# A change to a kernel

A Trainium2 kernel in raw Bass. Each change is traced through the code before it is run; then its result is given, and at the end why.

## The inputs

The reference program's inputs, by name, type and shape:

~~~text
x: float32 [32, 128, 128]
ctx_2048: float32 [32, 128, 256]
mask_BxS2_fk1: float32 [32, 128]
L0_xattn_W_src: float32 [256, 256]
L0_xattn_b_src: float32 [256]
L0_xattn_W_tgt: float32 [128, 128]
L0_xattn_b_tgt: float32 [128]
L0_xattn_W_out: float32 [128, 256]
L0_xattn_b_out: float32 [128]
L0_ffn_gate_w: float32 [8, 128]
L0_ffn_gate_b: float32 [8]
L0_ffn_w0: float32 [8, 256, 128]
L0_ffn_b0: float32 [8, 256]
L0_ffn_w1: float32 [8, 256, 128]
L0_ffn_b1: float32 [8, 256]
L0_ffn_w2: float32 [8, 128, 256]
L0_ffn_b2: float32 [8, 128]
~~~

## The kernel

This version passes the check below. Parts that the changes do not touch are left out, as marked.

~~~python
from contextlib import ExitStack
import concourse.bass as bass
from concourse import mybir
F32 = mybir.dt.float32
BF16 = mybir.dt.bfloat16
I32 = mybir.dt.int32
ALU = mybir.AluOpType
ACT = mybir.ActivationFunctionType
AX_X = mybir.AxisListType.X
P = 128
B, T, D, DS = 32, 128, 128, 256
HEADS, HD = 8, 16
HALF = HEADS // 2
E, H, TOPK = 8, 256, 2
EPS = 1e-5
FAR = -1.0e30
GROUPS = ((0, 19), (19, 13))
GB = max(size for _, size in GROUPS)
GTILES = [size * T * TOPK // P + E - 1 for _, size in GROUPS]
GT = max(GTILES)
TILES = sum(GTILES)
RC = D + 2
NOWHERE = 1 << 20
U = 4
R = 8
ROUTE = 20
SEND = ROUTE + 6
COMBINE = 7
AHEAD = 6
TURNS_SENT = -(-(TOPK * GROUPS[1][1] - AHEAD) // R)
assert GTILES[0] < (COMBINE - 1) * R and COMBINE * R + 2 + GROUPS[0][1] <= TILES
assert ROUTE % U == 0 and ROUTE - 2 >= GROUPS[0][1] - 1 and ROUTE + 7 < B
PAIRS = [(lo, min(lo + 2, GROUPS[0][1])) for lo in range(0, GROUPS[0][1], 2)]
SUMS = 4
LAST = [(lo, min(lo + 4, B)) for lo in range(GROUPS[1][0], B, 4)]
X_PIECES = (0, 2, 8, 16, B)
MASK_PIECES = (0, U, 3 * U, B)
WK, WV, WQ, WO, WG = 0, 2 * D, 4 * D, 5 * D, 7 * D
W_COLS = 7 * D + E
X0, XB0, X2 = 0, H, H + H // P
XB2 = X2 + 2 * D
X1 = XB2 + D // 2
XB1, X_COLS = X1 + H, X1 + H + H // P
C_IDENT, C_TRI, C_PATT, C_SEL = 0, P, 2 * P, 2 * P + HALF
C_REV, C_TILE = C_SEL + HEADS, C_SEL + HEADS + E
C_COLS = C_TILE + GT
BV, BO = 0, D
BIASES = 2 + E
def need(engine, sem, count):
    if not isinstance(count, int) or count > 0:
        engine.wait_ge(sem, count)
def live(b):
    return not isinstance(b, int) or 0 <= b < B
def stand(engine, waits_over):
    engine.sem_inc(waits_over, 1)
def upto(count):
    return min(count, B) if isinstance(count, int) else count
def build(nc, x, ctxT, w_attn, cols, mask, mask_row, gate_b, biases, w02, w1, consts, ids, out):
    with ExitStack() as stack:
        def sb(name, shape, dt=F32):
            return stack.enter_context(nc.sbuf_tensor(name, shape, dt))
        def sem(name):
            return stack.enter_context(nc.semaphore(name))
        xres = sb("xres", [P, B, D])
        rows = sb("rows", [P, B, TOPK, RC])
        ctx = sb("ctx", [P, 4, 2, T])
        wat = sb("wat", [P, W_COLS])
        ew = sb("ew", [P, E * X_COLS])
        bias3 = sb("bias3", [P, 2 * D], BF16)
        bias_f = sb("bias_f", [BIASES, D])
# ... lines 71 to 78 left out
        con = sb("con", [P, C_COLS])
        idsb = sb("idsb", [P, B * TOPK], I32)
        ident_b = sb("ident_b", [P, P], BF16)
        tri_b = sb("tri_b", [P, P], BF16)
        ones_b = sb("ones_b", [P, P], BF16)
        sel_b = sb("sel_b", [P, HEADS, P], BF16)
        onesf = sb("onesf", [P, E * GB])
        mhalf = sb("mhalf", [P, 1])
        warm = sb("warm", [P, 1])
# ... lines 88 to 113 left out
        logits = sb("logits", [P, B, E])
        top = sb("top", [P, 2, GB])
        first = sb("first", [P, 2, GB])
        eqs = sb("eqs", [P, GB, E])
        hot = sb("hot", [P, 2, GB, E])
        lower = sb("lower", [P, GB, E])
        gap = sb("gap", [P, GB])
        gexp = sb("gexp", [P, GB])
        gden = sb("gden", [P, GB])
        picked = sb("picked", [P, E * GB])
        running = sb("running", [P, E * GB])
        rowsum = sb("rowsum", [P, E])
        rowsum_b = sb("rowsum_b", [P, E], BF16)
        rowinc = sb("rowinc", [P, E])
        counts = sb("counts", [P, 2 * E])
        place = sb("place", [P, E])
        cnt_i = sb("cnt_i", [P, E], I32)
        tiles_f = sb("tiles_f", [P, E])
        tiles_inc = sb("tiles_inc", [P, E])
        posn = sb("posn", [P, E * GB])
        prod = sb("prod", [P, GB, E])
        dest_f = sb("dest_f", [P, 2, GB])
        dest_i = sb("dest_i", [P, 2, B], I32)
        tcmp = sb("tcmp", [P, GT, E])
        texp = sb("texp", [P, GT])
        tile_column = sb("tile_column", [P, TILES], I32)
        xs = sb("xs", [P, R, RC])
        exT = sb("exT", [P, 2, P])
        wbuf = sb("wbuf", [P, 4, X_COLS])
        silu = sb("silu", [P, 2, 2, P])
        hidT = sb("hidT", [P, 2, 2, P])
        ys = sb("ys", [P, R, D])
        yb = sb("yb", [P, SUMS, 2, TOPK * D])
        sorted_rows = nc.dram_tensor("sorted_rows", (TILES * P, RC), F32, kind="Internal").ap()
        expert_out = nc.dram_tensor("expert_out", (B * T * TOPK, D), F32, kind="Internal").ap()
        bank = [stack.enter_context(nc.psum_tensor(f"bank{i}", [P, 512], F32)) for i in range(8)]
        BK_XT, BK_KQ, BK_MAX, BK_SC, BK_PV, BK_TAIL = 0, 1, 2, 4, 6, 7
# ... lines 151 to 155 left out
        ld_mask = [sem(f"ld_mask{i}") for i in range(3)]
        ld_ew = sem("ld_ew")
        ld_ctx = [sem(f"ld_ctx{i}") for i in range(4)]
        blanked = sem("blanked")
        filled_later = sem("filled_later")
        bias_rows, bias_rows_e = sem("bias_rows"), sem("bias_rows_experts")
        waits_over = sem("waits_over")
        filled, filled_half = sem("gpsimd_filled"), sem("vector_filled")
# ... lines 164 to 179 left out
        act_kq, act_rows = sem("act_kq_bf16"), sem("act_rows")
        route = sem("route_step")
        gap_ready, gexp_ready = sem("gap_ready"), sem("gexp_ready")
        counts_in, counted, counts_read, routed = (sem(k) for k in ("counts_in", "counted", "counts_read", "routed"))
        sent = [sem(f"rows_sent{g}") for g in range(len(GROUPS))]
        ld_xs = [sem(f"ld_tile{i}") for i in range(R)]
        y_sent = [sem(f"y_sent{i}") for i in range(R)]
        pe_T, pe_H1, pe_H0, pe_Y = (sem(f"pe_{k}") for k in ("tile_transposed", "hidden1", "hidden0", "y"))
        act_exT, act_silu, act_y = (sem(f"act_{k}") for k in ("exT", "silu", "y"))
        dve_hid, dve_w = sem("dve_hid"), sem("dve_w")
# ... lines 190 to 194 left out
        def landing(lo, hi):
            at = GROUPS[1][0] * TOPK * RC
            flat = rows[:].rearrange("p b k c -> p (b k c)")[:, at:at + GROUPS[1][1] * TOPK * D]
            return flat.rearrange("p (b c) -> p b c", c=TOPK * D)[:, lo - GROUPS[1][0]:hi - GROUPS[1][0], :]
        def expert(engine, i):
            return engine.value_load(tile_column[0:1, bass.ds(i, 1)], min_val=0, max_val=(E - 1) * X_COLS)
        def loop_steps(engine, step, lo, hi):
            with engine.Fori(lo // U, hi // U) as q:
                base = engine.snap(q * U)
                for u in range(U):
                    step(base + u, u)
        def run_attention(engine, step, after=None):
            for n in range(-4, U):
                step(n, n % U)
                if after:
                    after(n)
            loop_steps(engine, step, U, ROUTE)
            for n in range(ROUTE, B + 3):
                step(n, n % U)
                if after:
                    after(n)
        @block.sync
        def _(sp):
            def load_x(i):
                lo, hi = X_PIECES[i:i + 2]
                sp.dma_start(xres[:, lo:hi, :], x[lo:hi].rearrange("b t d -> t b d")).then_inc(ld_x[i], 16)
            def load_mask(i):
                lo, hi = (b * T for b in MASK_PIECES[i:i + 2])
                sp.dma_start(maskr[:, lo:hi], mask_row[lo:hi].partition_broadcast(P)).then_inc(ld_mask[i], 16)
            load_x(0)
            sp.dma_start(wat[:], w_attn).then_inc(ld_w, 16)
            def step(n, u):
                b = n + 4
                if live(b):
                    need(sp, pe_c, b - 3)
                    sp.dma_start(ctx[:, u], ctxT[bass.ds(b, 1)].rearrange("b p c s -> p (b c) s")).then_inc(
                        ld_ctx[u], 16)
            for n in range(-4, 0):
# ... lines 233 to 255 left out
            for k in range(3):
                sp.dma_start(experts[k:k + 1, :, XB2:X1].bitcast(BF16), bias_p[2:BIASES, k, :]).then_inc(
                    bias_rows_e, 16)
            sp.dma_start(experts[:, :, X0:XB2], w02).then_inc(ld_ew, 16)
            sp.dma_start(experts[:, :, X1:X_COLS], w1).then_inc(ld_ew, 16)
            loop_steps(sp, step, 4, B - 4)
            def load_tile(i, r, q):
                need(sp, y_sent[r], 16 * q)
                sp.dma_start(xs[:, r, :], sorted_rows[bass.ds(i * P, P), :]).then_inc(ld_xs[r], 16)
            pairs = expert_out.rearrange("(b t k) d -> b t (k d)", b=B, k=TOPK)
            def load_pair(m):
                need(sp, dve_out, m - SUMS + 1)
                lo, hi = PAIRS[m]
                sp.dma_start(yb[:, m % SUMS, 0:hi - lo, :], pairs[lo:hi].rearrange("b t c -> t b c")).then_inc(
                    ld_yb[m % SUMS], 16)
            def load_tiles(lo, hi, combining=False):
                i = lo
                while i < hi:
# ... lines 274 to 278 left out
                    else:
# ... lines 280 to 282 left out
                        i = hi // R * R
            sp.wait_ge(sent[0], 16 * TOPK * GROUPS[0][1])
            sp.wait_ge(blanked, 16)
            for i in range(R):
                load_tile(i, i, 0)
            load_tiles(R, GTILES[0])
            sp.wait_ge(sent[1], 16 * TOPK * GROUPS[1][1])
            load_tiles(GTILES[0], COMBINE * R)
            for r in range(R):
# ... lines 292 to 298 left out
        def _(act):
            def load_mask(i):
                lo, hi = (b * T for b in MASK_PIECES[i:i + 2])
                act.dma_start(maskr[:, lo:hi], mask_row[lo:hi].partition_broadcast(P)).then_inc(ld_mask[i], 16)
# ... lines 303 to 308 left out
            def step(n, u):
                if live(n):
                    p = u % 2
                    for half, (scored, done) in enumerate(((pe_f0, act_exp0), (pe_f1, act_exp1))):
# ... lines 313 to 315 left out
                        nc.scalar.activation(
                            attn[:, p, HALF * half:HALF * half + HALF, :],
                            bank[BK_SC + half][:].rearrange("p (h t) -> p h t", h=HALF), ACT.Exp,
                            bias=keyb[:, bass.ds(n, 1)], scale=HD ** -0.5).then_inc(done, 1)
                        if half == 0:
                            transposed(n, u)
# ... lines 322 to 328 left out
                if live(n + 1):
# ... lines 330 to 333 left out
                    nc.scalar.activation(vaug[:, p, :, 0:HD],
                                         bank[BK_PV][:, 0:D].rearrange("p (h d) -> p h d", h=HEADS),
                                         ACT.Identity, scale=colsb[:, bass.ds(n + 3, 1)]).then_inc(act_v, 1)
                if live(n - 2):
                    p = u % 2
# ... lines 339 to 353 left out
            def transposed(n, u):
                if live(n + 2):
                    r = (u + 2) % 4
                    need(act, pe_a, n + 3)
                    need(act, pe_i, n - 1)
                    nc.scalar.copy(xnT[:, r, :], bank[BK_XT][:, 0:T]).then_inc(act_xnT, 1)
                if live(n - 2):
                    p = u % 2
                    need(act, pe_j, n - 1)
                    need(act, pe_k, n - 3)
                    nc.scalar.copy(x2T[:, p, :], bank[BK_TAIL][:, 0:T]).then_inc(act_x2T, 1)
            def weigh(g):
                act.wait_ge(gap_ready, g + 1)
                size = GROUPS[g][1]
                nc.scalar.activation(gexp[:, 0:size], gap[:, 0:size], ACT.Exp).then_inc(gexp_ready, 1)
            def after(n):
                if n == -1:
                    act.wait_ge(keyb_ready, 1)
                if n == U - 1:
                    act.dma_start(sorted_rows.rearrange("(i p) c -> p i c", p=P),
                                  blank[:].rearrange("p (i c) -> p i c", i=1).to_broadcast([P, TILES, RC])).then_inc(
                                      blanked, 16)
                if n == ROUTE + 2:
                    weigh(0)
            run_attention(act, step, after)
            def tile_T(i, p):
                need(act, pe_T, i + 1)
                need(act, pe_H0, i - 1)
                nc.scalar.copy(exT[:, p, :], bank[(BK_XT, BK_TAIL)[p]][:, 0:P]).then_inc(act_exT, 1)
            def tile_silu(i, p, w):
                need(act, pe_H1, i + 1)
                need(act, dve_hid, i - 1)
                for c in range(2):
                    last = nc.scalar.activation(silu[:, p, c, :], bank[BK_MAX + p][:, c * P:c * P + P], ACT.Silu,
                                                bias=wbuf[:, w, XB1 + c:XB1 + c + 1])
                last.then_inc(act_silu, 1)
            def tile_y(i, r, q):
                need(act, pe_Y, i + 1)
                need(act, y_sent[r], 16 * q)
                nc.scalar.activation(ys[:, r, :], bank[(BK_KQ, BK_PV)[r % 2]][:, 0:D], ACT.Identity,
                                     scale=xs[:, r, D + 1:D + 2]).then_inc(act_y, 1)
            def tile_step(i, r, q, qy):
                static = isinstance(i, int)
                if not static or i < TILES:
                    tile_silu(i, r % 2, r % 4)
                if not static or i >= 1:
                    tile_y(i - 1, (r - 1) % R, qy)
                if not static or i + 2 < TILES:
                    tile_T(i + 2, r % 2)
            def store(lo, hi):
                act.dma_start(out[lo:hi].rearrange("b t d -> t b d"), xres[:, lo:hi, :]).then_inc(st_out, 16)
# ... lines 405 to 426 left out
        def _(pool):
# ... lines 428 to 431 left out
            def after(n):
                if n == -4:
                    pool.wait_ge(ld_con, 16)
                    pool.wait_ge(ld_mask[0], 16)
                if n == 0:
                    pool.wait_ge(ld_mask[1], 16)
                if n == U - 1:
                    pool.wait_ge(ld_mask[2], 16)
            def rstd(done, v, agg, mv, ve, rs, c, r):
                need(pool, agg, c)
                stand(pool, waits_over)
                nc.gpsimd.tensor_scalar(ve[:, r:r + 1], mv[:, r, 1:2], EPS, None, ALU.add).then_inc(v, 1)
                need(pool, v, c)
                nc.gpsimd.tensor_tensor(rs[:, r:r + 1], ve[:, r:r + 1], mhalf[:], ALU.pow).then_inc(done, 1)
            patt = con[:, C_PATT:C_PATT + HALF].rearrange("p (j o) -> p j o", o=1).to_broadcast([P, HALF, T])
            def step(n, u):
# ... lines 448 to 450 left out
                if live(n + 3):
                    need(pool, dve_q, n + 2)
                    stand(pool, waits_over)
                    mrow = maskr[:, bass.ds((n + 3) * T, T)].rearrange("p (o t) -> p o t", o=1)
                    nc.gpsimd.tensor_tensor(headmask[:, (u + 1) % 2], mrow.to_broadcast([P, HALF, T]), patt,
                                            ALU.mult).then_inc(pool_hm, 1)
                if live(n - 1):
                    need(pool, dve_x2n, n - 4)
                    rstd(pool_rs2, pool_v2, dve_agg2, mv2, ve2, rs2, n, (u - 1) % 4)
            def send(g, b, k):
                nc.gpsimd.indirect_dma_start(
                    out=sorted_rows,
                    out_offset=bass.IndirectOffsetOnAxis(ap=dest_i[:, k, b:b + 1], axis=0),
                    in_=rows[:, b, k, :], in_offset=None,
                    bounds_check=TILES * P - 1, oob_is_err=False).then_inc(sent[g], 16)
            for n in range(-4, U):
                step(n, n % U)
                after(n)
                if n == -4:
                    nc.gpsimd.memset(experts[:, :, XB2:X1], 0.0).then_inc(filled_later, 1)
                    nc.gpsimd.memset(onesf[:], 1.0).then_inc(filled_later, 1)
                    nc.gpsimd.memset(blank[:], 0.0).then_inc(filled_later, 1)
                    pool.wait_ge(filled_later, 3)
                    nc.gpsimd.memset(blank[:, D:D + 1].bitcast(I32), NOWHERE).then_inc(filled_later, 1)
            loop_steps(pool, step, U, ROUTE)
            for n in range(ROUTE, SEND):
                step(n, n % U)
            waiting = [(b, k) for b in range(GROUPS[0][1]) for k in range(TOPK)]
            def send_some(count):
                for b, k in waiting[:count]:
                    send(0, b, k)
                del waiting[:count]
            pool.wait_ge(blanked, 16)
            pool.wait_ge(routed, 1)
            pool.wait_ge(act_rows, GROUPS[0][1])
            for n in range(SEND, B + 3):
                send_some(2 if live(n + 3) else 2)
                step(n, n % U)
                send_some(3 if live(n + 3) else 3)
            send_some(len(waiting))
            def send_y(i, r):
                need(pool, act_y, i + 1)
                stand(pool, waits_over)
                nc.gpsimd.indirect_dma_start(
                    out=expert_out,
                    out_offset=bass.IndirectOffsetOnAxis(ap=xs[:, r, D:D + 1].bitcast(I32), axis=0),
                    in_=ys[:, r, :], in_offset=None,
                    bounds_check=B * T * TOPK - 1, oob_is_err=False).then_inc(y_sent[r], 16)
            waiting = [(b, k) for b in range(GROUPS[1][0], B) for k in range(TOPK)]
            pool.wait_ge(act_rows, B)
            pool.wait_ge(routed, 2)
            for b, k in waiting[:AHEAD]:
                send(1, b, k)
            for i in range(TURNS_SENT * R):
                send_y(i, i % R)
                for b, k in waiting[AHEAD + i:AHEAD + i + 1]:
                    send(1, b, k)
            with pool.Fori(TURNS_SENT, TILES // R) as q:
                base = pool.snap(q * R)
                for r in range(R):
                    send_y(base + r, r)
            for i in range(TILES // R * R, TILES):
                send_y(i, i % R)
        @block.vector
        def _(dve):
            nc.vector.memset(kb[:, 0].bitcast(F32), 0.0).then_inc(filled_half, 1)
            def prepare():
                dve.wait_ge(ld_bias, 32)
                nc.vector.tensor_scalar(maskb[:], maskn[:], 0.0, FAR, ALU.is_equal, ALU.mult).then_inc(masked, 1)
                nc.vector.tensor_copy(bias_p[:, 0, :], bias_f[:]).then_inc(bias_split, 1)
                dve.wait_ge(bias_split, 1)
                nc.vector.tensor_tensor(bias_r[:, 0, :], bias_f[:], bias_p[:, 0, :], ALU.subtract).then_inc(bias_split, 1)
                dve.wait_ge(bias_split, 2)
                nc.vector.tensor_copy(bias_p[:, 1, :], bias_r[:, 0, :]).then_inc(bias_split, 1)
                dve.wait_ge(bias_split, 3)
                nc.vector.tensor_tensor(bias_r[:, 1, :], bias_r[:, 0, :], bias_p[:, 1, :], ALU.subtract).then_inc(
                    bias_split, 1)
                dve.wait_ge(bias_split, 4)
                nc.vector.tensor_copy(bias_p[:, 2, :], bias_r[:, 1, :]).then_inc(bias_split, 1)
                dve.wait_ge(ld_cols, 16)
                nc.vector.tensor_scalar(keyb[:], colsb[:, 2:2 + B], 0.0, FAR, ALU.is_equal, ALU.mult).then_inc(
                    keyb_ready, 1)
                dve.wait_ge(ld_con, 16)
                nc.vector.tensor_copy(ident_b[:], con[:, C_IDENT:C_IDENT + P]).then_inc(idents_ready, 1)
            def batch(b):
                return xres[:, bass.ds(b, 1), :].rearrange("p b d -> p (b d)")
            def stats(b, v, bn, st):
                stand(dve, waits_over)
                nc.vector.bn_stats(st[:, v % 2, :], batch(b)).then_inc(bn, 1)
            def aggregate(b, v, bn, agg, st, mv, used):
                need(dve, bn, b + 1)
                need(dve, used, b - 3)
                stand(dve, waits_over)
                nc.vector.bn_aggr(mv[:, v, :], st[:, v % 2, :]).then_inc(agg, 1)
            def step(n, u):
# ... lines 546 to 549 left out
                if live(n + 3):
                    need(dve, pool_rs1, n + 4)
                    need(dve, pe_a, n + 2)
                    nc.vector.tensor_scalar(xn[:, p1, :], batch(n + 3), mv1[:, s3, 0:1], rs1[:, s3:s3 + 1],
                                            ALU.subtract, ALU.mult).then_inc(dve_xn, 1)
                if live(n + 4):
                    stats(n + 4, s4, dve_bn1, st1)
                if isinstance(n, int):
                    between(n, 0)
                if live(n - 2):
                    need(dve, pe_k, n - 1)
                    nc.vector.tensor_tensor(logits[:, bass.ds(n - 2, 1), :].rearrange("p b e -> p (b e)"),
                                            bank[BK_TAIL][:, 0:E], gbias[:], ALU.add).then_inc(dve_logit, 1)
                if live(n + 1):
                    for half, scored in enumerate((pe_d0, pe_d1)):
# ... lines 565 to 575 left out
                if live(n - 1):
                    need(dve, pe_i, n)
                    nc.vector.tensor_tensor(batch(n - 1), bank[BK_TAIL][:, 0:D], batch(n - 1), ALU.add).then_inc(
                        dve_x1, 1)
                if live(n + 1):
                    need(dve, dve_mh, n + 2)
                    nc.vector.tensor_tensor(parts[:, :, 1, :], nm, parts[:, :, 0, :], ALU.subtract).then_inc(dve_mneg, 1)
                if live(n - 1):
                    need(dve, dve_x1, n)
# ... lines 585 to 591 left out
                if live(n + 2):
# ... lines 593 to 595 left out
                    for half in range(2):
                        s = slice(64 * half, 64 * half + 64)
                        last = nc.vector.scalar_tensor_tensor(
                            kz[s, p2, half, :], bank[BK_KQ][s, 0:T], colsb[s, 0:1],
                            maskr[s, bass.ds((n + 2) * T, T)], ALU.add, ALU.mult)
                    last.then_inc(dve_k, 1)
                    need(dve, pool_hm, n + 3)
                    q = bank[BK_KQ][:, T:2 * T].rearrange("p (o t) -> p o t", o=1).to_broadcast([P, HALF, T])
                    nc.vector.scalar_tensor_tensor(q4[:, p2], q, colsb[:, 1:2], headmask[:, p2], ALU.add,
                                                   ALU.mult).then_inc(dve_q, 1)
                if live(n - 1):
                    need(dve, pool_rs2, n)
                    need(dve, pe_j, n - 2)
                    need(dve, act_rows, n - 2)
                    nc.vector.tensor_scalar(x2n[:, p1, :], batch(n - 1), mv2[:, s_1, 0:1], rs2[:, s_1:s_1 + 1],
                                            ALU.subtract, ALU.mult).then_inc(dve_x2n, 1)
                if live(n + 2):
                    need(dve, dve_q, n + 3)
                    need(dve, pe_d1, n + 1)
                    nc.vector.tensor_copy(q4b[0:64, 0, p2], q4[0:64, p2]).then_inc(dve_qb, 1)
                if isinstance(n, int):
                    between(n, 1)
                pv = bank[BK_PV][:, 0:HEADS * (HD + 1)].rearrange("p (h d) -> p h d", h=HEADS)
                if live(n):
                    need(dve, pe_g, n + 1)
                    nc.vector.reciprocal(rsum[:, p, :], pv[:, :, HD]).then_inc(dve_rs, 1)
                    need(dve, dve_rs, n + 1)
                    need(dve, pe_h, n - 1)
                    nc.vector.tensor_tensor(upd[:, p, :].rearrange("p (h d) -> p h d", h=HEADS), pv[:, :, 0:HD],
                                            rsum[:, p, :].rearrange("p (h o) -> p h o", o=1).to_broadcast(
                                                [P, HEADS, HD]), ALU.mult).then_inc(dve_upd, 1)
            steps = [0]
            def link(instruction):
                steps[0] += 1
                instruction.then_inc(route, 1)
                dve.wait_ge(route, steps[0])
            def wide(ap, shape, where):
                return ap.rearrange(where, o=1).to_broadcast(shape)
            def of_group(g):
                lo, size = GROUPS[g]
                return slice(lo, lo + size), size
            def one_by_expert(shape):
                return con[:, C_REV:C_REV + E].rearrange("p (o e) -> p o e", o=1).to_broadcast(shape)
            def find(g, k):
                members, size = of_group(g)
                shape = [P, size, E]
                if k == 0:
                    dve.wait_ge(dve_logit, members.stop)
                src = lower[:, 0:size] if k else logits[:, members, :]
                eq, best = eqs[:, 0:size], top[:, k, 0:size]
                link(nc.vector.tensor_reduce(best, src, AX_X, ALU.max))
                link(nc.vector.tensor_tensor(eq, src, wide(best, shape, "p (b o) -> p b o"), ALU.is_equal))
                link(nc.vector.tensor_tensor(eq, eq, one_by_expert(shape), ALU.mult))
            def mark(g, k):
                members, size = of_group(g)
                shape = [P, size, E]
                which = first[:, k, 0:size]
                link(nc.vector.tensor_reduce(which, eqs[:, 0:size], AX_X, ALU.max))
                link(nc.vector.tensor_tensor(hot[:, k, 0:size], wide(which, shape, "p (b o) -> p b o"),
                                             one_by_expert(shape), ALU.is_equal))
                if k == 0:
                    link(nc.vector.scalar_tensor_tensor(lower[:, 0:size], hot[:, 0, 0:size], -3.0e38,
                                                        logits[:, members, :], ALU.mult, ALU.add))
            def tally(g):
                size = of_group(g)[1]
                nc.vector.tensor_tensor(gap[:, 0:size], top[:, 1, 0:size], top[:, 0, 0:size], ALU.subtract).then_inc(
                    gap_ready, 1)
                pk = picked[:, 0:E * size]
                link(nc.vector.tensor_tensor(pk.rearrange("p (e b) -> p b e", e=E), hot[:, 0, 0:size],
                                             hot[:, 1, 0:size], ALU.add))
                link(nc.vector.tensor_reduce(rowsum[:], pk.rearrange("p (e b) -> p e b", e=E), AX_X, ALU.add))
                nc.vector.tensor_copy(rowsum_b[:], rowsum[:]).then_inc(counts_in, 1)
            def number(g):
                size = of_group(g)[1]
                pk, run = picked[:, 0:E * size], running[:, 0:E * size]
                link(nc.vector.tensor_tensor_scan(run, onesf[:, 0:E * size], pk, 0.0, ALU.mult, ALU.add))
                link(nc.vector.tensor_tensor_scan(rowinc[:], onesf[:, 0:E], rowsum[:], 0.0, ALU.mult, ALU.add))
                link(nc.vector.tensor_tensor(run, run, pk, ALU.subtract))
                link(nc.vector.tensor_tensor(rowinc[:], rowinc[:], rowsum[:], ALU.subtract))
            def weights(g):
                members, size = of_group(g)
                dve.wait_ge(gexp_ready, g + 1)
                link(nc.vector.tensor_scalar(gden[:, 0:size], gexp[:, 0:size], 1.0, None, ALU.add))
                weight = rows[:, members, :, D + 1]
                link(nc.vector.reciprocal(weight[:, :, 0], gden[:, 0:size]))
                link(nc.vector.tensor_tensor(weight[:, :, 1], gexp[:, 0:size], weight[:, :, 0], ALU.mult))
            def whole_tiles(g, src):
                dve.wait_ge(counted, g + 1)
                nc.vector.tensor_copy(counts[:], src[:, 0:2 * E]).then_inc(counts_read, 1)
                dve.wait_ge(counts_read, g + 1)
                link(nc.vector.tensor_scalar(cnt_i[:], counts[:, E:2 * E], float(P - 1), None, ALU.add))
                link(nc.vector.tensor_scalar(cnt_i[:], cnt_i[:], P.bit_length() - 1, None, ALU.logical_shift_right))
                link(nc.vector.tensor_copy(tiles_f[:], cnt_i[:]))
                link(nc.vector.tensor_tensor_scan(tiles_inc[:], onesf[:, 0:E], tiles_f[:], 0.0, ALU.mult, ALU.add))
            def places(g):
                size = of_group(g)[1]
                link(nc.vector.tensor_tensor(place[:], tiles_inc[:], tiles_f[:], ALU.subtract))
                link(nc.vector.scalar_tensor_tensor(place[:], place[:], float(P), counts[:, 0:E], ALU.mult, ALU.add))
                link(nc.vector.tensor_tensor(place[:], place[:], rowinc[:], ALU.subtract))
                by_expert = (t[:, 0:E * size].rearrange("p (e b) -> p e b", e=E) for t in (posn, running))
                link(nc.vector.tensor_tensor(*by_expert, wide(place[:], [P, E, size], "p (e o) -> p e o"), ALU.add))
            def pick_rows(g, k):
                size = of_group(g)[1]
                pos = posn[:, 0:E * size].rearrange("p (e b) -> p b e", e=E)
                link(nc.vector.tensor_tensor(prod[:, 0:size], hot[:, k, 0:size], pos, ALU.mult))
                link(nc.vector.tensor_reduce(dest_f[:, k, 0:size], prod[:, 0:size], AX_X, ALU.add))
            def end_rows(g):
                members, size = of_group(g)
                nc.vector.tensor_scalar(dest_i[:, :, members], dest_f[:, :, 0:size], float(sum(GTILES[:g]) * P), None,
                                        ALU.add).then_inc(routed, 1)
            def table(g):
                tiles, first_tile = GTILES[g], sum(GTILES[:g])
                shape = [P, tiles, E]
                link(nc.vector.tensor_tensor(
                    tcmp[:, 0:tiles], tiles_inc[:].rearrange("p (o e) -> p o e", o=1).to_broadcast(shape),
                    wide(con[:, C_TILE:C_TILE + tiles], shape, "p (i o) -> p i o"), ALU.is_le))
                link(nc.vector.tensor_reduce(texp[:, 0:tiles], tcmp[:, 0:tiles], AX_X, ALU.add))
                link(nc.vector.tensor_scalar(tile_column[:, first_tile:first_tile + tiles], texp[:, 0:tiles],
                                             float(E - 1), float(X_COLS), ALU.min, ALU.mult))
            def between(n, late):
                at = (n - ROUTE, late)
                if at == (0, 1):
                    find(0, 0)
                if at == (1, 0):
                    mark(0, 0)
                if at == (1, 1):
                    find(0, 1)
                if at == (2, 0):
                    mark(0, 1)
                if at == (2, 1):
                    tally(0)
                if at == (3, 0):
                    number(0)
                if at == (3, 1):
                    weights(0)
                if at == (4, 0):
                    whole_tiles(0, bank[BK_KQ])
                if at == (4, 1):
                    places(0)
                if at == (5, 0):
                    pick_rows(0, 0)
                if at == (5, 1):
                    pick_rows(0, 1)
                    end_rows(0)
                if at == (6, 1):
                    table(0)
            def after(n):
                if n in (-4, -3):
                    half = n + 4
                    row = 64 - 64 * half
                    dve.wait_ge(filled, 2)
                    nc.vector.memset(q4b[row:row + 1, half], 1.0).then_inc(filled_half, 1)
                if n == -3:
                    prepare()
                    dve.wait_ge(ld_x[1], 16)
                    dve.wait_ge(filled, 8)
                    dve.wait_ge(ld_mask[0], 16)
                if n == -2:
                    nc.vector.tensor_copy(sel_b[:], con[:, C_SEL:C_SEL + HEADS].rearrange(
                        "p (j o) -> p j o", o=1).to_broadcast([P, HEADS, P])).then_inc(idents_ready, 1)
                if n == 1:
                    dve.wait_ge(ld_small, 32)
                    dve.wait_ge(ld_mask[1], 16)
                if n == U - 1:
                    nc.vector.tensor_copy(tri_b[:], con[:, C_TRI:C_TRI + P])
                    nc.vector.tensor_copy(rows[:, :, :, D:D + 1].rearrange("p b k o -> p (b k o)").bitcast(I32), idsb[:])
                    dve.wait_ge(ld_x[2], 16)
                    dve.wait_ge(ld_x[3], 16)
                    dve.wait_ge(ld_mask[2], 16)
                    dve.wait_ge(filled_later, 4)
            dve.wait_ge(ld_x[0], 16)
            run_attention(dve, step, after)
            for k in range(TOPK):
                find(1, k)
                mark(1, k)
            tally(1)
            number(1)
            weights(1)
            whole_tiles(1, bank[BK_MAX])
            places(1)
            for k in range(TOPK):
                pick_rows(1, k)
            end_rows(1)
            table(1)
            def tile_w(i, p, e):
                need(dve, pe_Y, i - 3)
                need(dve, dve_hid, i - 3)
                nc.vector.tensor_copy(wbuf[:, p, :], ew[:, bass.ds(e, X_COLS)]).then_inc(dve_w, 1)
            def tile_hid(i, p, w):
                need(dve, act_silu, i + 1)
                need(dve, pe_H0, i + 1)
                need(dve, pe_Y, i - 1)
                for c in range(2):
                    last = nc.vector.scalar_tensor_tensor(
                        hidT[:, p, c, :], bank[BK_SC + p][:, c * P:c * P + P], wbuf[:, w, XB0 + c:XB0 + c + 1],
                        silu[:, p, c, :], ALU.add, ALU.mult)
                last.then_inc(dve_hid, 1)
            def tile_step(i, r):
                more = not isinstance(i, int) or i + 2 < TILES
                e = expert(dve, i + 2) if more else None
                tile_hid(i, r % 2, r % 4)
                if more:
                    tile_w(i + 2, (r + 2) % 4, e)
            def combine(m, k):
                lo, hi = PAIRS[m]
                if k == 0:
                    dve.wait_ge(ld_yb[m % SUMS], 16 * (m // SUMS + 1))
                if k == 1:
                    dve.wait_ge(dve_y0, m + 1)
                nc.vector.tensor_tensor(xres[:, lo:hi, :], xres[:, lo:hi, :],
                                        yb[:, m % SUMS, 0:hi - lo, k * D:k * D + D], ALU.add).then_inc(
                                            (dve_y0, dve_out)[k], 1)
            dve.wait_ge(ld_ew, 32)
            dve.wait_ge(bias_rows_e, 48)
            for i in range(2):
                tile_w(i, i, expert(dve, i))
            for i in range(R):
                tile_step(i, i)
            with dve.Fori(1, COMBINE) as q:
                for r in range(R):
                    tile_step(q * R + r, r)
            for i in range(COMBINE * R, TILES):
                tile_step(i, i % R)
                m = (i - COMBINE * R) // 2 - 1
                if 0 <= m < len(PAIRS):
                    combine(m, i % 2)
            for i, (lo, hi) in enumerate(LAST):
                dve.wait_ge(ld_last[i], 16)
                for k in range(TOPK):
                    if k:
                        dve.wait_ge(dve_y0, len(PAIRS) + i + 1)
                    nc.vector.tensor_tensor(xres[:, lo:hi, :], xres[:, lo:hi, :],
                                            landing(lo, hi)[:, :, k * D:k * D + D], ALU.add).then_inc((dve_y0, dve_last)[k], 1)
        @block.tensor
        def _(pe):
            ident = con[:, C_IDENT:C_IDENT + P]
            def mm(o, lhsT, rhs, start=True, stop=True):
                return nc.tensor.matmul(o, lhsT, rhs, start=start, stop=stop)
            def step(n, u):
# ... lines 835 to 848 left out
                if isinstance(n, int) and n == ROUTE + 4:
                    pe.wait_ge(dve_q, n + 2)
                    count(0, bank[BK_KQ])
                if live(n - 2):
                    need(pe, act_x2T, n - 1)
                    mm(bank[BK_TAIL][:, 0:E], x2T[:, u % 2, :], wat[:, WG:WG + E]).then_inc(pe_k, 1)
                if live(n + 1):
# ... lines 856 to 859 left out
                    for half, done in enumerate((pe_d0, pe_d1)):
                        dst = bank[BK_MAX + half]
                        keys = kb[:, half, bass.ds(n + 1, 1), :].rearrange("p b s -> p (b s)")
                        for j in range(HALF):
# ... lines 864 to 869 left out
                if live(n + 1):
# ... lines 871 to 876 left out
                    for c in range(2):
                        mm(dst, ctx[:, r, c, :], wat[:, WV + D * c:WV + D * c + D], start=c == 0, stop=False)
                    mm(dst, ones_b[:], bias3[:, BV:BV + D], start=False).then_inc(pe_c, 1)
                if live(n - 1):
                    dst = bank[BK_TAIL][:, 0:D]
                    need(pe, act_updT, n)
                    mm(dst, updT[:, (u - 1) % 2, :], wat[:, WO + D:WO + 2 * D], stop=False)
                    mm(dst, xnT[:, (u - 1) % 4, :], wat[:, WO:WO + D], start=False, stop=False)
                    mm(dst, ones_b[:], bias3[:, BO:BO + D], start=False).then_inc(pe_i, 1)
                if live(n + 2):
                    r = (u + 2) % 4
# ... lines 888 to 890 left out
                    if isinstance(n, int) and n == ROUTE + 4:
                        pe.wait_ge(counts_read, 1)
                    for c in range(2):
                        mm(bank[BK_KQ][:, 0:T], wat[:, WK + D * c:WK + D * c + D], ctx[:, r, c, :], start=c == 0,
# ... lines 895 to 904 left out
            def ctx_loads(n, u, ahead):
                if isinstance(n, int):
                    return 16 * ((n + ahead) // 4 + 1)
                return (n - u) * 4 + 16 * ((u + ahead) // 4 + 1)
            def weighted(n, p, half):
                need(pe, (act_exp0, act_exp1)[half], n + 1)
                for h in range(HALF * half, HALF * half + HALF):
                    last = mm(bank[BK_PV][:, h * (HD + 1):(h + 1) * (HD + 1)], attn[:, p, h, :], vaug[:, p, h, :])
                if half == 1:
                    last.then_inc(pe_g, 1)
            def scores(n, u, half):
                p = u % 2
                dst = bank[BK_SC + half]
                if half == 0:
                    need(pe, dve_mT, n + 1)
                need(pe, (act_exp0, act_exp1)[half], n)
                mm(dst[:].rearrange("p (h t) -> p h t", h=HALF), kz[:, p, half, :], q4[:, p], stop=False)
                for j in range(HALF):
                    last = mm(dst[:, j * T:j * T + T], sel_b[:, HALF * half + j, :], mT[:, p, :], start=False, stop=j == HALF - 1)
                last.then_inc((pe_f0, pe_f1)[half], 1)
            def count(g, dst):
                pe.wait_ge(counts_in, g + 1)
                mm(dst[:, 0:E], tri_b[:], rowsum_b[:])
                mm(dst[:, E:2 * E], ones_b[:], rowsum_b[:]).then_inc(counted, 1)
            def after(n):
                if n == -3:
                    pe.wait_ge(ld_con, 16)
                    pe.wait_ge(ld_w, 16)
                if n == -2:
                    pe.wait_ge(filled, 8)
                    pe.wait_ge(filled_half, 3)
                    pe.wait_ge(mask_rows, 32)
                    pe.wait_ge(bias_rows, 48)
                    pe.wait_ge(idents_ready, 1)
                if n == -1:
                    pe.wait_ge(idents_ready, 2)
            run_attention(pe, step, after)
            def tile_T(i, r, q):
                need(pe, ld_xs[r], (q + 1) * 16)
                need(pe, act_exT, i - 1)
                nc.tensor.transpose(bank[(BK_XT, BK_TAIL)[r % 2]][:, 0:P], xs[:, r, 0:D], ident).then_inc(pe_T, 1)
            def tile_H(i, p, w):
                need(pe, act_exT, i + 1)
                need(pe, dve_w, i + 1)
                need(pe, act_silu, i - 1)
                for c in range(2):
                    last = mm(bank[BK_MAX + p][:, c * P:c * P + P], wbuf[:, w, X1 + c * P:X1 + c * P + P], exT[:, p, :])
                last.then_inc(pe_H1, 1)
                need(pe, dve_hid, i - 1)
                for c in range(2):
                    last = mm(bank[BK_SC + p][:, c * P:c * P + P], wbuf[:, w, X0 + c * P:X0 + c * P + P], exT[:, p, :])
                last.then_inc(pe_H0, 1)
            def tile_Y(i, p, w):
                need(pe, dve_hid, i + 1)
                need(pe, act_y, i - 1)
                dst = bank[(BK_KQ, BK_PV)[p]][:, 0:D]
                for c in range(2):
                    mm(dst, hidT[:, p, c, :], wbuf[:, w, X2 + c * D:X2 + c * D + D], start=c == 0, stop=False)
                mm(dst, ones_b[:], wbuf[:, w, XB2:X1].bitcast(BF16), start=False).then_inc(pe_Y, 1)
            def tile_step(i, r, q):
                static = isinstance(i, int)
                if not static or i < TILES:
                    tile_H(i, r % 2, r % 4)
                if not static or i >= 1:
                    tile_Y(i - 1, (r - 1) % 2, (r - 1) % 4)
                if not static or i + 2 < TILES:
                    tile_T(i + 2, (r + 2) % R, q if r < R - 2 else q + 1)
            count(1, bank[BK_MAX])
            pe.wait_ge(dve_logit, B)
            pe.wait_ge(dve_upd, B)
            tile_T(0, 0, 0)
            tile_T(1, 1, 0)
            for i in range(R):
                tile_step(i, i, 0)
            with pe.Fori(1, TILES // R) as q:
                for r in range(R):
                    tile_step(q * R + r, r, q)
            for i in range(TILES // R * R, TILES + 1):
                tile_step(i, i % R, i // R)
def kernel(**inputs):
    import numpy as np
    import concourse.bacc as bacc
    from concourse.bass_utils import run_bass_kernel_spmd
    def get(name):
        return np.asarray(inputs[name])
    def c(a):
        return np.ascontiguousarray(a)
    x, context, mask = get("x"), get("ctx_2048"), get("mask_BxS2_fk1")
    w_src, w_tgt, w_out = get("L0_xattn_W_src"), get("L0_xattn_W_tgt"), get("L0_xattn_W_out")
# ... lines 994 to 1010 left out
    consts[:, C_TILE:C_TILE + GT] = np.arange(GT)[None, :]
    token = (np.arange(B)[None, :, None] * T + p[:, None, None]) * TOPK + np.arange(TOPK)[None, None, :]
    arrays = {
        "x": c(x), "ctxT": ctxT, "w_attn": w_attn, "cols": cols, "mask": c(mask), "mask_row": c(mask.reshape(1, -1)[0]),
        "gate_b": c(get("L0_ffn_gate_b")), "biases": biases, "w02": c(np.concatenate([wx[0], w2], 2)), "w1": c(wx[1]), "consts": consts,
        "ids": c(token.reshape(P, B * TOPK).astype(np.int32)),
    }
    nc = bacc.Bacc("TRN2", target_bir_lowering=False, num_devices=1)
    handles = {k: nc.dram_tensor(k, v.shape, mybir.dt.from_np(v.dtype), kind="ExternalInput").ap()
               for k, v in arrays.items()}
    out = nc.dram_tensor("out", (B, T, D), F32, kind="ExternalOutput").ap()
# ... lines 1022 to 1025 left out
~~~

## The check

Each version is built for the chip and then run in the instruction-level simulator with its race detector on. The run must end, and the outputs must be finite and agree with the reference within bounds. A version can fail by a data race, a semaphore race, a deadlock, NaN or inf, wrong values, a read of memory that it has not written, or a refusal by the build. The simulator fills memory that was never written with NaN and refuses most reads of bytes that still belong to an earlier tile.

## Change 1, to the kernel above

~~~diff
--- before.py
+++ after.py
@@ -26,8 +26,8 @@
 ROUTE = 20
 SEND = ROUTE + 6
 COMBINE = 7
-AHEAD = 6
-TURNS_SENT = -(-(TOPK * GROUPS[1][1] - AHEAD) // R)
+AHEAD = 8
+TURNS_SENT = -(-2 * (TOPK * GROUPS[1][1] - AHEAD) // R)
 assert GTILES[0] < (COMBINE - 1) * R and COMBINE * R + 2 + GROUPS[0][1] <= TILES
 assert ROUTE % U == 0 and ROUTE - 2 >= GROUPS[0][1] - 1 and ROUTE + 7 < B
 PAIRS = [(lo, min(lo + 2, GROUPS[0][1])) for lo in range(0, GROUPS[0][1], 2)]
@@ -131,7 +131,7 @@
         tiles_f = sb("tiles_f", [P, E])
         tiles_inc = sb("tiles_inc", [P, E])
         posn = sb("posn", [P, E * GB])
-        prod = sb("prod", [P, GB, E])
+        prod = sb("prod", [P, TOPK, GB, E])
         dest_f = sb("dest_f", [P, 2, GB])
         dest_i = sb("dest_i", [P, 2, B], I32)
         tcmp = sb("tcmp", [P, GT, E])
@@ -503,8 +503,9 @@
                 send(1, b, k)
             for i in range(TURNS_SENT * R):
                 send_y(i, i % R)
-                for b, k in waiting[AHEAD + i:AHEAD + i + 1]:
-                    send(1, b, k)
+                if i % 2 == 0:
+                    for b, k in waiting[AHEAD + i // 2:AHEAD + i // 2 + 1]:
+                        send(1, b, k)
             with pool.Fori(TURNS_SENT, TILES // R) as q:
                 base = pool.snap(q * R)
                 for r in range(R):
@@ -625,10 +626,11 @@
                                             rsum[:, p, :].rearrange("p (h o) -> p h o", o=1).to_broadcast(
                                                 [P, HEADS, HD]), ALU.mult).then_inc(dve_upd, 1)
             steps = [0]
-            def link(instruction):
+            def link(instruction, wait=True):
                 steps[0] += 1
                 instruction.then_inc(route, 1)
-                dve.wait_ge(route, steps[0])
+                if wait:
+                    dve.wait_ge(route, steps[0])
             def wide(ap, shape, where):
                 return ap.rearrange(where, o=1).to_broadcast(shape)
             def of_group(g):
@@ -668,9 +670,9 @@
             def number(g):
                 size = of_group(g)[1]
                 pk, run = picked[:, 0:E * size], running[:, 0:E * size]
-                link(nc.vector.tensor_tensor_scan(run, onesf[:, 0:E * size], pk, 0.0, ALU.mult, ALU.add))
+                link(nc.vector.tensor_tensor_scan(run, onesf[:, 0:E * size], pk, 0.0, ALU.mult, ALU.add), wait=False)
                 link(nc.vector.tensor_tensor_scan(rowinc[:], onesf[:, 0:E], rowsum[:], 0.0, ALU.mult, ALU.add))
-                link(nc.vector.tensor_tensor(run, run, pk, ALU.subtract))
+                link(nc.vector.tensor_tensor(run, run, pk, ALU.subtract), wait=False)
                 link(nc.vector.tensor_tensor(rowinc[:], rowinc[:], rowsum[:], ALU.subtract))
             def weights(g):
                 members, size = of_group(g)
@@ -694,11 +696,12 @@
                 link(nc.vector.tensor_tensor(place[:], place[:], rowinc[:], ALU.subtract))
                 by_expert = (t[:, 0:E * size].rearrange("p (e b) -> p e b", e=E) for t in (posn, running))
                 link(nc.vector.tensor_tensor(*by_expert, wide(place[:], [P, E, size], "p (e o) -> p e o"), ALU.add))
-            def pick_rows(g, k):
+            def pick_rows(g):
                 size = of_group(g)[1]
-                pos = posn[:, 0:E * size].rearrange("p (e b) -> p b e", e=E)
-                link(nc.vector.tensor_tensor(prod[:, 0:size], hot[:, k, 0:size], pos, ALU.mult))
-                link(nc.vector.tensor_reduce(dest_f[:, k, 0:size], prod[:, 0:size], AX_X, ALU.add))
+                pos = posn[:, 0:E * size].rearrange("p (o e b) -> p o b e", e=E, o=1)
+                link(nc.vector.tensor_tensor(prod[:, :, 0:size], hot[:, :, 0:size],
+                                             pos.to_broadcast([P, TOPK, size, E]), ALU.mult))
+                link(nc.vector.tensor_reduce(dest_f[:, :, 0:size], prod[:, :, 0:size], AX_X, ALU.add))
             def end_rows(g):
                 members, size = of_group(g)
                 nc.vector.tensor_scalar(dest_i[:, :, members], dest_f[:, :, 0:size], float(sum(GTILES[:g]) * P), None,
@@ -733,12 +736,14 @@
                 if at == (4, 1):
                     places(0)
                 if at == (5, 0):
-                    pick_rows(0, 0)
+                    pick_rows(0)
+                    end_rows(0)
                 if at == (5, 1):
-                    pick_rows(0, 1)
-                    end_rows(0)
-                if at == (6, 1):
                     table(0)
+            def tile_w(i, p, e):
+                need(dve, pe_Y, i - 3)
+                need(dve, dve_hid, i - 3)
+                nc.vector.tensor_copy(wbuf[:, p, :], ew[:, bass.ds(e, X_COLS)]).then_inc(dve_w, 1)
             def after(n):
                 if n in (-4, -3):
                     half = n + 4
@@ -763,6 +768,11 @@
                     dve.wait_ge(ld_x[3], 16)
                     dve.wait_ge(ld_mask[2], 16)
                     dve.wait_ge(filled_later, 4)
+                if n == B:
+                    dve.wait_ge(ld_ew, 32)
+                    dve.wait_ge(bias_rows_e, 48)
+                    for i in range(2):
+                        tile_w(i, i, expert(dve, i))
             dve.wait_ge(ld_x[0], 16)
             run_attention(dve, step, after)
             for k in range(TOPK):
@@ -773,14 +783,9 @@
             weights(1)
             whole_tiles(1, bank[BK_MAX])
             places(1)
-            for k in range(TOPK):
-                pick_rows(1, k)
+            pick_rows(1)
             end_rows(1)
             table(1)
-            def tile_w(i, p, e):
-                need(dve, pe_Y, i - 3)
-                need(dve, dve_hid, i - 3)
-                nc.vector.tensor_copy(wbuf[:, p, :], ew[:, bass.ds(e, X_COLS)]).then_inc(dve_w, 1)
             def tile_hid(i, p, w):
                 need(dve, act_silu, i + 1)
                 need(dve, pe_H0, i + 1)
@@ -805,10 +810,6 @@
                 nc.vector.tensor_tensor(xres[:, lo:hi, :], xres[:, lo:hi, :],
                                         yb[:, m % SUMS, 0:hi - lo, k * D:k * D + D], ALU.add).then_inc(
                                             (dve_y0, dve_out)[k], 1)
-            dve.wait_ge(ld_ew, 32)
-            dve.wait_ge(bias_rows_e, 48)
-            for i in range(2):
-                tile_w(i, i, expert(dve, i))
             for i in range(R):
                 tile_step(i, i)
             with dve.Fori(1, COMBINE) as q:
~~~

### Trace

1. The diff, hunk by hunk.
 - `AHEAD` goes 6 to 8 and `TURNS_SENT` is recomputed; both steer the Pool sends on `sent[1]` and `y_sent`.
 - `prod` becomes [P, TOPK, GB, E].
 - Pool sends one group-1 piece on every even `i` instead of on every `i`.
 - `link` gains `wait=False`, used on two instructions in `number` (`running`, `route`).
 - `pick_rows` handles both k at once (`hot`, `posn`, `prod`, `dest_f`).
 - `end_rows(0)` moves to (5, 0) and `table(0)` to (5, 1).
 - `tile_w` is defined earlier. Its first two calls, with the `ld_ew` and `bias_rows_e` waits, move to `after(B)` (`wbuf`, `ew`, `tile_column`, `dve_w`).

2. Send counts. GTILES is [19*2+7, 13*2+7] = [45, 33], so TILES = 78. Group 1 has 26 pieces. The new expression is -(-2*18 // 8) = -(-36 // 8) = 5; the old one gave 3. Eight pieces go first, indices 0..7. In the loop i = 0 sends index 8, i = 2 sends 9, i = 18 sends 17, i = 34 sends 25. From i = 36 the slice is empty. All 26 are sent once, so `sent[1]` reaches 16*26 = 416, exactly what SP waits for. `Fori(5, 9)` covers i = 40..71 and the tail covers 72..77, so every tile gets one `send_y`.

3. Can the slower sends deadlock with SP? SP loads tiles 0..44 after `sent[0]` and `blanked`, and only then waits for `sent[1]`. The last group-1 piece follows `send_y(34)`, which needs `act_y` 35. ACT issues `tile_y(34)` in its step 35, after `tile_T(36)`; PE issues `tile_Y(34)` in its step 35, after `tile_T(36)`. Tile 36 is below 45, and its load needs the store of tile 28, which Pool issued earlier. DVE's `tile_hid(34)` waits for ACT and PE work on tile 34 only, and `combine` starts past tile 56. The inside of `load_tiles` is partly left out, but its bounds are printed as (R, GTILES[0]) and (GTILES[0], COMBINE * R). No cycle appears: 34 + 2 stays below 45.

4. Do later group-1 scatters touch what SP reads meanwhile? `end_rows(1)` adds 45*128 = 5760 to the places, so the scatters land at tile 45 or later. SP reads tiles up to 44 until `sent[1]` reaches 416. The source `rows` of group 1 is reused through `landing`, over members 19..31. Those loads follow SP's `sent[1]` wait in the printed order, apart from left-out lines after it. Reads of `sorted_rows` and writes into it stay disjoint until the full count, and the Trainium skill (DMA: Bandwidth & Descriptors) states that only the full increment means landed; the total of all 26 cannot be met early.

5. `number` with fewer waits. Let `route` stand at s. The scan into `running` brings s+1 unwaited. The scan into `rowinc` reads `onesf` and `rowsum`, neither written by the first; it then waits for s+2. That value needs both increments, so both scans are complete. Next `run - pk` writes `running`, unwaited, making s+3; `rowinc - rowsum` touches other buffers and waits for s+4, again needing both. The first reader of `running` is `places`, much later. `picked` was written by a waited link in `tally`. The Trainium skill (VectorE: DVE Perf Modes) warns that a same-engine read after write needs a semaphore; no dependent pair here is adjacent without one. `steps[0]` still counts every increment, so later waits stay exact.

6. `pick_rows` shapes. For g = 0, size 19: `posn[:, 0:152]` viewed as "p (o e b) -> p o b e" is [P, 1, 19, 8], steps b = 1, e = 19, broadcast to [P, 2, 19, 8]. `hot[:, :, 0:19]` is [P, 2, 19, 8]; `prod[:, :, 0:19]` matches. For g = 1, size 13, `posn[:, 0:104]` has e step 13, as `places` wrote it. Is the rank legal? Partition plus three free steps: the skill's SBUF page takes partitions from dim 0 with later dims as element steps, and the companion DVE page names this layout as three 3-D patterns. Three free dims fit if those three exclude the partition, which the SBUF page's separate channel count supports. The reduce reads three free dims and writes `dest_f[:, :, 0:size]`, [P, 2, size], over X, the last dim. All operands are fp32 in SBUF starting at partition 0, so the mixed-quadrant hang cannot apply.

7. Are all bytes written? `hot[:, 0]` and `hot[:, 1]` come from `mark(g, 0)` and `mark(g, 1)`, both earlier and linked. `prod` is wholly written over the slice before the reduce, with a link wait between. `dest_f` is complete before `end_rows` by the reduce's wait. The growth of `prod` is 19*8*4 = 608 bytes per partition; the full total cannot be formed from the printed lines.

8. Timing of `end_rows(0)` and `table(0)`. (4, 1) runs `places(0)`, so `posn` is ready for (5, 0). Pool waits `routed` 1 at n = 26, now signalled at DVE's n = 25 early. `table(0)` at (5, 1) needs `tiles_inc`, from `whole_tiles(0)` at (4, 0). (6, 1) is now empty, and nothing printed depended on it. `end_rows(0)` reads `dest_f` with no own wait; `dest_f` is next overwritten by `pick_rows(1)`, after `table(0)` and many `route` waits.

9. Early `tile_w` at n = 32. `expert(dve, 0)` and `expert(dve, 1)` read `tile_column[0:1, 0]` and `[0:1, 1]`. Is the table in place? `table(0)` filled columns 0..44 at n = 25 and its last link waited for completion, so the register loads read written data. `table(1)` later writes 45..77, disjoint. The `ld_ew` 32 and `bias_rows_e` 48 waits moved along, before the copies. SP queues those loads ahead of `loop_steps`, so they do not wait for DVE's n = 33 or 34; no cycle forms.

10. Who else uses `wbuf` there? It is its own allocation, and PE and ACT read it only in the tile phase. PE's `tile_H(0)` waits `dve_w` 1. ACT's bias read in `tile_silu` follows `pe_H1`, hence that same wait. `need(…, i - 3)` is skipped for i = 0, 1. Slots 0 and 1 are next rewritten for tiles 4 and 5, whose waits on `pe_Y` and `dve_hid` are unchanged. `dve_w` still counts tiles 0, 1, 2 in order. `tile_w` is defined before `after` uses it, and the later `tile_step` sees the same function.

11. Weighing. No fault was found. The riskiest new access is the register read of `tile_column` at n = 32; the last `link` in `table(0)` with its `dve.wait_ge(route, steps[0])` closes it. Next is the slower send, closed by 34 + 2 < 45. A small doubt stays over the three-free-dim broadcast operand and the space total. The forecast is that the version passes.

Verdict before the run: it passes the check (chance of passing: 88 in 100).

### Result

The version failed with a data race.

~~~text
PsumBankConflict: PSUM bank conflict (core 0): PE WRITE(bank2) and the earlier DVE READ(bank2) both use PSUM bank 2, partitions 0-31, and nothing orders them: the earlier instruction is DVE instruction #684 and engine PE is only synchronized with DVE instructions through #676.
Prior Instruction I-3694 : DVE TensorCopy wait:S[counted]>=2 out=[dt.float32@counts_set:[[16, 128], [1, 16]]] in=[dt.float32@bank2_set:[[512, 128], [1, 16]]]  update:S[counts_read]++1
Current Instruction I-5974 :  PE Matmult wait:S[dve_w]>=1 out=[dt.float32@bank2_set:[[512, 128], [1, 128]]] in=[dt.float32@exT_set:[[256, 128], [1, 128]], dt.float32@wbuf_set+578:[[3344, 128], [1, 128]]] start_tensor_calc=True stop_tensor_calc=True tile_size=(128, 128) tile_position=(0, 0) 
~~~

## Trying a fix

The message sets PE's write of bank2, waiting on `dve_w` 1, against DVE #684, the `tensor_copy` in `whole_tiles(1, bank[BK_MAX])`. `BK_MAX` is 2, so the write is `tile_H(0)`. PE knows DVE through #676: counting back over one copy, three links of `weights` and four of `number` reaches `rowsum_b`, that is `counts_in` 2. Formerly `tile_w(0)` came after `table(1)`, so `dve_w` 1 also covered that copy. Moving the first `tile_w` calls into `after` at `n == B` puts this increment before the copy. Step 10 checked `wbuf` and missed the bank. A repair must make PE wait for `counts_read` 2 before `tile_H(0)`. After `tile_T(1, 1, 0)` it keeps the early copies and leaves both transposes free. Tile 1 uses bank3, which `count` does not touch.

~~~diff
--- before.py
+++ after.py
@@ -976,4 +976,5 @@
             tile_T(0, 0, 0)
             tile_T(1, 1, 0)
+            pe.wait_ge(counts_read, 2)
             for i in range(R):
                 tile_step(i, i, 0)
~~~

`counts_read` reaches 2 only when the group-1 copy completes, so `tile_H(0)` can no longer meet it, and ACT's later read of bank2 follows through `pe_H1`. The copy needs `counted` 2, which PE issues earlier, and `gexp_ready` 2, which the old `dve_w` wait needed too, so no new cycle appears. The remaining risk is a hidden second fault among the other hunks; the banks used next are covered by `dve_logit`, `dve_upd` and `dve_hid`. Chance of passing: 88 in 100.

The patched version passed the check.

The run confirms that ordering `tile_H(0)` after the group-1 count copy removes the conflict, and it brought out no second fault; the patched version was not run on a chip. The wait cures the fault and keeps every line of the change. It holds PE's queue until that copy is done: tile 0's hidden matmuls, and behind them the transpose of tile 2 and tile 1's hidden matmuls. `tile_Y(0)` needs `dve_hid` 1, which DVE gives only after `table(1)`, so it was never free to run earlier. The word "must" in the try is too strong: moving the first `tile_w` calls back behind the copy would also restore the order, but would take back that hunk. No hunk was run alone, so none is proven by itself.

## Why change 1 failed

The rule is in the Trainium skill's PSUM page: accesses of two engines to one bank and quadrant need an order between them. By that page a run on a chip can go wrong too, with PSUM_COLLISION and bad reads if the two overlap in time; the first matmul of `tile_H(0)` also writes over the columns that hold the counts. Before the change, DVE's program order from `whole_tiles(1, bank[BK_MAX])` to `tile_w(0)` protected the read.

The trace in hindsight. Step 10 went wrong. It quotes "PE's `tile_H(0)` waits `dve_w` 1" and tests that wait only for `wbuf`, as if it guarded nothing else. Both uses of the bank are printed, `bank[BK_MAX + p]` in `tile_H` and `whole_tiles(1, bank[BK_MAX])`, and the failing version has no printed PE wait for `counts_read` 2; the patched version adds one.

Step 9 checked the moved block's own waits and inputs, not the waits on its increment. No step visited `count(1, bank[BK_MAX])`.

Step 3 has a smaller slip: `tile_hid(34)` does not wait for tile 34 alone, as `need(dve, pe_Y, i - 1)` also asks for `pe_Y` 33, that is tile 32. Its finding of no cycle stands. The send numbers (26 pieces, 5 turns, last piece at i = 34) are right.

To carry over. When a producer that increments a semaphore is moved earlier on its queue, list every wait on that semaphore and every access after it, PSUM banks included, and check that none relied on work the producer used to follow.
